# A change to a kernel

A Trainium2 kernel in raw Bass. Each change is traced through the code before it is run; then its result is given, and at the end why.

## The inputs

From the reference program:

~~~python
kernel_name = 'mk_decoder_postln_d1_seqx_r8_1399c3'
~~~

The reference program's inputs, by name, type and shape:

~~~text
x: float32 [4, 256, 256]
itok_BxS_13_99985: int32 [4, 256]
ctx_2048: float32 [4, 256, 256]
L0_attn_Wq: float32 [256, 256]
L0_attn_bq: float32 [256]
L0_attn_Wk: float32 [64, 256]
L0_attn_bk: float32 [64]
L0_attn_Wv: float32 [64, 256]
L0_attn_bv: float32 [64]
L0_attn_Wo: float32 [256, 256]
L0_attn_bo: float32 [256]
L0_ffn_ln1_w: float32 [256]
L0_ffn_ln2_w: float32 [256]
L0_ffn_Wq: float32 [256, 256]
L0_ffn_Wk: float32 [256, 256]
L0_ffn_Wv: float32 [256, 256]
L0_ffn_Wo: float32 [256, 256]
L0_ffn_A: float32 [256, 16]
L0_ffn_B: float32 [16, 1024]
L0_ffn_W_in_base: float32 [1024, 256]
L0_ffn_W_up_base: float32 [1024, 256]
L0_ffn_W_down: float32 [256, 1024]
~~~

## The kernel

This version passes the check below. Parts that the changes do not touch are left out, as marked.

~~~python
from contextlib import ExitStack
import numpy as np
import concourse.bass as bass
from concourse import mybir
P = 128
BATCHES, SEQ, D = 4, 256, 256
TOKENS = BATCHES * SEQ
TILES = TOKENS // P
HALF = 512
HALVES = TOKENS // HALF
HT = HALF // P
KT = D // P
HEADS, HD = 16, 16
KV_HEADS = 4
GROUP = 4
GROUPS = HEADS // GROUP
VW = 32
EXPERTS, EF = 4, 256
TOKENS_PER_EXPERT = 12500 // EXPERTS
FF = 1024
FT = FF // P
RANK = 16
MOD_SCALE = 0.1
LN_EPS, RMS_EPS = 1e-5, 1e-6
SM_SCALE = HD ** -0.5
MASKED = -1e30
PARTS = 3
RUNS = [3, 2, 1]
STACK = HD * sum(RUNS)
AHEAD = 6
BUFFERS = 3
DMA_DONE = 16
COPIES = 3
WIDE = 3 * D
F32, F32R, BF16, I32 = mybir.dt.float32, mybir.dt.float32r, mybir.dt.bfloat16, mybir.dt.int32
ALU = mybir.AluOpType
ACT = mybir.ActivationFunctionType
AX = mybir.AxisListType.X
ONES_PAIR = float(np.array([0x3F803F80], np.uint32).view(np.float32)[0])
RING = {"PROJ": 1, "V": 1, "S": 1, "MAXT": 1, "ST": 1, "YT": 1, "WO": 1, "TR": 2, "HID": 1, "MOD": 1,
        "WOA": 1}
def make_plan():
    plan, later = [], []
    def add(*step):
        plan.append(step)
    def one_later():
        if later:
            add(*later.pop(0))
    def flush():
        while later:
            one_later()
    def units(a, u):
        if a == 0:
            return [("PROJ", 0, u, "k", 0), ("PROJ", 0, u, "q", 0), ("PROJ", 0, u, "q", 1)]
        return [("PROJ", 1, u, w, m) for m in range(KT) for w in "kq"]
    def norm_steps(*kinds_at):
        return [(kind, *at) for at in kinds_at for kind in ("RSTD", "NORM")]
    def attend(a, fill):
        order = [(b, g) for b in range(BATCHES) for g in range(GROUPS)]
        ahead = order[AHEAD:]
        projected = max([t for t in fill if ("PROJ", a, 1, "q", 1) in fill[t]], default=-1) + 1
        maxima, turns = [], []
        for t in range(len(order) + 1):
            if maxima:
                add("MAXT", a, maxima.pop())
            for _ in range(2):
                at = len(order) - len(ahead)
                if ahead and at <= t + AHEAD and (at < len(order) // 2 or t > projected):
                    b, g = ahead.pop(0)
                    add("S", a, b, g)
                    if g == GROUPS - 1:
                        maxima.append(b)
            if t < len(order):
                add("ST", a, *order[t])
            if turns:
                add(*turns[0])
                if turns.pop()[3]:
                    later.extend(after(a, order[t - 2][0]))
            if t:
                b, g = order[t - 1]
                add("PV", a, b, g)
                if g % 2:
                    add("EVAC", a, b, g // 2)
                    turns.append(("TURN", a, b, g // 2))
            one_later()
            for step in fill.get(t, ()):
                add(*step)
        later.extend(turns + after(a, BATCHES - 1))
    def after(a, b):
        if a == 0:
            return [("YT", a, b), ("WO", a, b), *norm_steps(("ln1", b))]
        return [("YT", a, b), ("MOD", a, b)]
    for step in units(0, 0):
# ... lines 94 to 106 left out
    attend(0, {**{4 + 2 * e: [("SPLIT", "ctx", e)] for e in range(EXPERTS)}, 12: [("TR", "x1", 0)]})
    add("HID", "moe", 0, 0)
    one_later()
    one_later()
    add("MULT", "moe", 0, 0)
    add("HID", "moe", 0, 1)
    one_later()
    one_later()
    one_later()
    add("MULT", "moe", 0, 1)
    add("DOWN", "moe", 0, 0)
    add("HID", "moe", 0, 2)
    add("MULT", "moe", 0, 2)
    add("DOWN", "moe", 0, 1)
    add("TR", "x1", 1)
    add("HID", "moe", 0, 3)
    add("MULT", "moe", 0, 3)
    add("DOWN", "moe", 0, 2)
    add("HID", "moe", 1, 0)
    add("DOWN", "moe", 0, 3)
    add("RSTD", "ln2", 0)
    add("MULT", "moe", 1, 0)
    add("NORM", "ln2", 0)
    add("HID", "moe", 1, 1)
    add("MULT", "moe", 1, 1)
# ... lines 132 to 136 left out
    first = units(1, 0)
# ... lines 138 to 159 left out
    add(*second[0])
    add(*second[1])
    attend(1, {0: [second[2]], 1: [second[3]], 2 * GROUPS: [("V", 1, 1)],
               4 * GROUPS - 1: [("SPLIT", "x", 0), ("SPLIT", "w", 0), ("SPLIT_B",), ("SPLIT", "w", 1)]})
    for u in range(HALVES):
        for f in range(FT):
            add("HID", "ffn", u, f)
            add("MULT", "ffn", u, f)
            if u == 0 and f + 2 < FT:
                add("SPLIT", "w", f + 2)
            if (u, f) == (0, FT // 2):
                add("SPLIT", "x", 1)
            one_later()
            if f:
                add("DOWN", "ffn", u, f - 1)
        add("DOWN", "ffn", u, FT - 1)
        later.extend(norm_steps(("ln3", u)) + [("OUT", u)])
    flush()
    return plan
PLAN = make_plan()
def count_steps():
    nth, ring, seen, filled, released = {}, {}, {}, [0, 0], [0, 0]
    for step in PLAN:
        kind = step[0]
        seen[kind] = seen.get(kind, 0) + 1
        nth[step] = seen[kind]
        if kind in RING:
            slot = sum(filled) % 2
            filled[slot] += 1
            ring[step] = (slot, filled[slot], released[slot])
            released[slot] += RING[kind]
    return nth, ring
NTH, RING_AT = count_steps()
def step_at(kind, n):
    return [s for s in PLAN if s[0] == kind][n - 1]
def rows_of(step):
    return KV_HEADS * HD if step[1] == 0 and step[3] == "k" else P
def step_count(kind, a):
    return sum(s[:2] == (kind, a) for s in PLAN)
def decoder_layer(nc, x_tok, x_feat, token_ids, ctx_t, wq1, bq1, wk1, bk1, wv1, bv1, wo1, bo1, ln1, ln2,
                  wq2, wk2, wv2, wo2, a_in, b_in, w_ffn, rope_in, out):
    with ExitStack() as ctx:
        def sb(name, shape, dt=F32):
            return ctx.enter_context(nc.sbuf_tensor(name, shape, dt))
        def psum(name, shape):
            return ctx.enter_context(nc.psum_tensor(name, shape, F32))
        starts = {}
        def sb_region(name, shape, dt=F32):
            t = sb(name, shape, dt)
            starts[name] = nc.sbuf_base - int(np.prod(shape[1:])) * mybir.dt.size(dt)
            return t
        def over(region, at, name, shape, dt=F32R):
            return nc.alloc_sbuf_tensor_at(name, shape, dt, offset=starts[region] + at)
        def sem(name):
            return ctx.enter_context(nc.semaphore(name))
        def dram(name, shape, dt):
            return nc.dram_tensor(name, shape, dt, kind="Internal").ap()
# ... lines 217 to 219 left out
        accs = [attn_out, turned_ps]
        xT = sb_region("xT", [P, KT, TOKENS])
        X = sb("X", [P, TILES, D])
        xn = sb("xn", [P, HT, D])
        ids = xn[:].rearrange("p t n -> p (t n)").bitcast(I32)
        xmT = sb("xmT", [P, KT, TOKENS])
        xhT = sb_region("xhT", [P, KT, TOKENS])
        full = sb("full", [P, 2, HALF])
        parts = sb("parts", [P, 2, PARTS, HALF], BF16)
        qs = sb_region("qs", [P, HALVES, HEADS, HALF], BF16)
        ks = sb_region("ks", [P, HALVES, HEADS, HALF], BF16)
# ... lines 231 to 256 left out
        ctx_sb = sb_region("ctx_sb", [P, EXPERTS * KT, EF])
# ... lines 258 to 267 left out
        kb = 1024
        x1_h = [over("xhT", 0, "x1_h0", [P, KT, HALF]), over("o_sb", 0, "x1_h1", [P, KT, HALF])]
        x1_l = [over("xhT", 4 * kb, "x1_l0", [P, KT, HALF]), over("yT", 0, "x1_l1", [P, KT, HALF])]
        hidden_h = [over("xT", 0, "hidden_h0", [P, 2 * HALF]), over("probs", 8 * kb, "hidden_h1", [P, 2 * HALF])]
        hidden_l = [over("xT", 4 * kb, "hidden_l0", [P, 2 * HALF]), over("probs", 12 * kb, "hidden_l1", [P, 2 * HALF])]
        w_raw = over("ctx_sb", 0, "w_raw", [P, FT, WIDE], F32)
        b_raw = over("masks", 0, "b_raw", [COPIES * RANK, FF], F32)
        w_h, w_l = over("ks", 0, "w_h", [P, FT, WIDE]), over("qs", 0, "w_l", [P, FT, WIDE])
        xh_h, xh_l = over("ks", 24 * kb, "xh_h", [P, KT, TOKENS]), over("qs", 24 * kb, "xh_l", [P, KT, TOKENS])
        scratch = {s: dram("scratch_" + "_".join(map(str, s[1:])), (PARTS, rows_of(s), HALF), BF16)
                   for s in PLAN if s[0] == "PROJ"}
        m_scratch = [dram(f"m_scratch{a}", (PARTS, BATCHES, 2 * HEADS, P), BF16) for a in range(2)]
        slot_full = [sem(f"slot_full{i}") for i in range(2)]
        slot_free = [sem(f"slot_free{i}") for i in range(2)]
        in_k1, in_q1, in_rope, in_v1, in_x2, in_x, in_ids, in_attn, in_ctx, in_attn2, in_ffn = (
            sem(n) for n in ("in_k1", "in_q1", "in_rope", "in_v1", "in_x2", "in_x", "in_ids", "in_attn", "in_ctx", "in_attn2",
                             "in_ffn"))
        consts_ready = sem("consts_ready")
        masks_ready, v_cleared, ones_ready = sem("masks_ready"), sem("v_cleared"), sem("ones_ready")
        bias_added = sem("bias_added")
        one_ready, split_done = sem("one_ready"), sem("split_done")
        parts_stored = {s: sem("parts_stored_" + "_".join(map(str, s[1:]))) for s in PLAN if s[0] == "PROJ"}
        stacked = {s: sem("stacked_" + "_".join(map(str, s[1:]))) for s in PLAN if s[0] == "PROJ"}
# ... lines 291 to 296 left out
        z_ready, var_ready, rstd_ready, norm_ready, xn_ready, x2_ready = (
            sem(n) for n in ("z_ready", "var_ready", "rstd_ready", "norm_ready", "xn_ready", "x2_ready"))
        high_done, low_done, x1_high, hidden_ready, mod_ready = (
            sem(n) for n in ("high_done", "low_done", "x1_high", "hidden_ready", "mod_ready"))
        b_ready = sem("b_ready")
        silu_ready, masked_ready, down_done = (sem(n) for n in ("silu_ready", "masked_ready", "down_done"))
        out_stored = sem("out_stored")
        pool_chain, dve_chain = sem("pool_chain"), sem("dve_chain")
        def slot_of(step):
            return slots[RING_AT[step][0]]
        def filled(eng, step):
            slot, value, _ = RING_AT[step]
            eng.wait_ge(slot_full[slot], value)
        def release(ins, step):
            ins.then_inc(slot_free[RING_AT[step][0]], 1)
        def released(eng, step, by=None):
            slot, _, before = RING_AT[step]
            eng.wait_ge(slot_free[slot], before + (by or RING[step[0]]))
        def chained(eng, semaphore):
            count = [0]
            def link(ins):
                count[0] += 1
                ins.then_inc(semaphore, 1)
                eng.wait_ge(semaphore, count[0])
            return link
        def split_parts(step):
            _, what, i = step
            if what == "ctx":
                return tuple(t[:, KT * i:KT * (i + 1), :] for t in (ctx_sb, ctx_h, ctx_l))
            if what == "w":
                return tuple(t[:, i, :] for t in (w_raw, w_h, w_l))
            return tuple(t[:, :, cols_of(i)] for t in (xhT, xh_h, xh_l))
        def norm_tiles(kind, i):
            return range(2 * i, 2 * i + 2) if kind == "ln1" else range(HT * i, HT * i + HT)
        def cols_of(u):
            return slice(HALF * u, HALF * (u + 1))
        def stack(eng, step):
            _, a, u, w, m = step
            n = NTH[step]
            rows = rows_of(step)
            eng.wait_ge(split_done, n)
            eng.dma_start(scratch[step].rearrange("t p n -> p t n"), parts[0:rows, n % 2]) \
                .then_inc(parts_stored[step], DMA_DONE)
            eng.wait_ge(parts_stored[step], DMA_DONE)
            if a == 1:
                filled(eng, ("ST", 0, BATCHES - 1, GROUPS - 1))
            heads = rows // HD
            dst = (qs if w == "q" else ks)[:, u, P // HD * m:P // HD * m + heads, :].rearrange("p h n -> p (h n)")
            src = scratch[step].rearrange("t (d h) n -> (t d) (h n)", h=heads)
            row = 0
            for run in RUNS:
                first = 0 if w == "q" else PARTS - run
                eng.dma_start(dst[row:row + HD * run], src[HD * first:HD * (first + run)]) \
                    .then_inc(stacked[step], DMA_DONE)
                row += HD * run
        block = ctx.enter_context(nc.Block())
        @block.sync
        def _(sp):
            sp.dma_start(wk1_sb[:], wk1).then_inc(in_k1, DMA_DONE)
            sp.dma_start(xT[:, :, 0:HALF], x_feat[:, :, 0:HALF]).then_inc(in_k1, DMA_DONE)
            sp.dma_start(wq1_sb[:], wq1).then_inc(in_q1, DMA_DONE)
            def stack_maxima(step):
                _, a, b = step
                n = NTH[step]
                released(sp, step)
                sp.dma_start(m_scratch[a][:, b].rearrange("t r n -> r t n"), max_parts[:, n % 2]) \
                    .then_inc(max_stored, DMA_DONE)
                sp.wait_ge(max_stored, DMA_DONE * n)
                for qt in range(2):
                    c = SEQ * (b % 2) + P * qt
                    sp.dma_start(qs[STACK:STACK + PARTS, b // 2, :, c:c + P],
                                 m_scratch[a][:, b, HEADS * qt:HEADS * (qt + 1), :]) \
                        .then_inc(max_stacked[step], DMA_DONE)
            for step in PLAN:
                if step[0] == "PROJ":
                    stack(sp, step)
                if step == ("ST", 0, 1, 0):
                    sp.dma_start(ctx_sb[:], ctx_t).then_inc(in_ctx, DMA_DONE)
                    for dst, src in ((ln1_sb, ln1), (ln2_sb, ln2), (wq2_sb, wq2), (wk2_sb, wk2), (wv2_sb, wv2)):
                        sp.dma_start(dst[:], src).then_inc(in_attn2, DMA_DONE)
                if step[0] == "MAXT":
                    stack_maxima(step)
                if step[0] == "ST" and step[1] == 1 and 6 <= GROUPS * step[2] + step[3] < 6 + FT:
                    f = GROUPS * step[2] + step[3] - 6
                    if f == 0:
                        sp.wait_ge(down_done, NTH["DOWN", "moe", 1, EXPERTS - 1])
                        for i in range(COPIES):
                            sp.dma_start(b_raw[RANK * i:RANK * (i + 1), :], b_in).then_inc(in_ffn, DMA_DONE)
                    sp.dma_start(w_raw[:, f, :], w_ffn[:, f, :]).then_inc(in_ffn, DMA_DONE)
                if step[0] == "OUT":
                    u = step[1]
                    sp.wait_ge(norm_ready, NTH["NORM", "ln3", u] - HALVES)
                    sp.dma_start(out[:, HT * u:HT * (u + 1), :], X[:, HT * u:HT * (u + 1), :]) \
                        .then_inc(out_stored, DMA_DONE)
            sp.wait_ge(out_stored, DMA_DONE * HALVES)
        @block.gpsimd
        def _(pool):
            link = chained(pool, pool_chain)
# ... lines 395 to 407 left out
            link(pool.memset(v[:], 0.0))
            pool.memset(v[:, :, HD:HD + 1], 1.0).then_inc(v_cleared, 1)
            pool.wait_ge(v_cleared, 1)
            pool.memset(ks[STACK:STACK + PARTS].rearrange("p u h n -> p (u h n)").bitcast(F32), ONES_PAIR) \
                .then_inc(ones_ready, 1)
            pool.wait_ge(ones_ready, 1)
            def expert_masks():
                pool.wait_ge(in_ids, DMA_DONE)
                at_least = masks[:, EXPERTS - 1, :]
                for e in range(EXPERTS - 1):
                    lo, hi = float(TOKENS_PER_EXPERT * e), float(TOKENS_PER_EXPERT * (e + 1))
                    link(pool.tensor_scalar(masks[:, e, :], ids[:], hi, None, ALU.is_lt))
                    if e:
                        link(pool.tensor_scalar(at_least, ids[:], lo, None, ALU.is_ge))
                        link(pool.tensor_tensor(masks[:, e, :], masks[:, e, :], at_least, ALU.mult))
                pool.tensor_scalar(at_least, ids[:], float(TOKENS_PER_EXPERT * (EXPERTS - 1)), None, ALU.is_ge) \
                    .then_inc(masks_ready, 1)
# ... lines 425 to 448 left out
                    for t in norm_tiles("ln2", step[1]):
# ... lines 450 to 462 left out
        def _(act):
# ... lines 464 to 475 left out
            for step in PLAN:
# ... lines 477 to 511 left out
                if kind == "TR":
# ... lines 513 to 520 left out
                    else:
                        act.wait_ge(in_attn2, 5 * DMA_DONE)
                        for k in (1, 0):
                            if k == 0:
# ... lines 525 to 530 left out
                if kind == "SPLIT":
                    if step[1] == "ctx":
                        act.wait_ge(in_ctx, DMA_DONE)
                    elif step[1] == "w":
                        act.wait_ge(in_ffn, (FT + COPIES) * DMA_DONE)
                    if step[1] != "ctx":
                        filled(act, ("ST", 1, BATCHES - 1, GROUPS - 1))
                    src, high, _ = split_parts(step)
                    act.activation(high, src, ACT.Copy).then_inc(high_done, 1)
                if kind == "HID":
                    n = NTH[step]
# ... lines 542 to 547 left out
                if kind == "MOD":
                    filled(act, step)
                    if NTH[step] > 1:
                        act.wait_ge(mod_ready, NTH[step] - 1)
                    act.activation(tanh[:], slot_of(step)[0:COPIES * RANK, 0:SEQ], ACT.Tanh).then_inc(tanh_ready, 1)
        @block.vector
        def _(dve):
# ... lines 555 to 587 left out
            def moments_of(step, tiles, eps, scale=None):
                for t in tiles:
                    ins = dve.bn_stats(stats[:, t, :], X[:, t, :])
                link(ins)
                for t in tiles:
                    ins = dve.bn_aggr(moments[:, t, :], stats[:, t, :])
                link(ins)
                s = slice(tiles[0], tiles[-1] + 1)
                dve.tensor_scalar(shifted[:, s], moments[:, s, 1], eps, None, ALU.add).then_inc(var_ready, 1)
            for step in PLAN:
# ... lines 598 to 658 left out
                if kind == "RSTD":
                    _, what, i = step
                    tiles = norm_tiles(what, i)
                    if what == "ln1":
                        moments_of(step, tiles, LN_EPS)
                    else:
                        dve.wait_ge(down_done, NTH["DOWN", "moe", i, EXPERTS - 1] if what == "ln2"
                                    else NTH["DOWN", "ffn", i, FT - 1])
                        if what == "ln3":
                            dve.wait_ge(x2_ready, i + 1)
                        for j in range(2):
                            xs = X[:, tiles[2 * j]:tiles[2 * j] + 2, :].rearrange("p t n -> p (t n)")
                            ins = dve.scalar_tensor_tensor(out=xs, in0=xs, scalar=1.0 if what == "ln2" else 2.0,
                                                           in1=accs[j][:], op0=ALU.mult, op1=ALU.add)
                        ins.then_inc(z_ready, 1)
                        dve.wait_ge(z_ready, i + 1 + (HALVES if what == "ln3" else 0))
                        moments_of(step, tiles, LN_EPS)
                if kind == "NORM":
# ... lines 677 to 688 left out
                    for t in norm_tiles(what, i):
                        ins = dve.tensor_scalar(X[:, t, :], X[:, t, :], moments[:, t, 0:1], rstd[:, t:t + 1],
                                                ALU.subtract, ALU.mult)
                    ins.then_inc(norm_ready, 1)
                if kind == "TR":
                    _, what, u = step
# ... lines 695 to 714 left out
                if kind == "MULT":
                    _, what, u, i = step
                    step, n = ("HID", what, u, i), NTH[step]
                    if n > 2:
                        dve.wait_ge(down_done, n - 2)
                    width = 2 * HALF if what == "moe" else HALF
                    h = silu[:, n % 2, 0:width]
# ... lines 722 to 728 left out
                        ins = dve.tensor_tensor(h, h, slot_of(step)[:, HALF:2 * HALF], ALU.mult)
                    release(ins, step)
                    released(dve, step)
                    high = hidden_h[n % 2][:, 0:width]
                    link(dve.tensor_copy(high, h))
                    dve.tensor_tensor(hidden_l[n % 2][:, 0:width], h, high.bitcast(F32), ALU.subtract) \
                        .then_inc(hidden_ready, 1)
                if kind == "SPLIT":
                    dve.wait_ge(high_done, NTH[step])
                    src, high, low = split_parts(step)
                    dve.tensor_tensor(low, src, high.bitcast(F32), ALU.subtract).then_inc(low_done, 1)
                if kind == "SPLIT_B":
                    dve.wait_ge(in_ffn, (FT + COPIES) * DMA_DONE)
                    link(dve.tensor_copy(b3[:], b_raw[:]))
                    last = slice((COPIES - 1) * RANK, COPIES * RANK)
                    dve.tensor_tensor(b3[last, :], b_raw[last, :], b3[last, :].bitcast(F32), ALU.subtract) \
                        .then_inc(b_ready, 1)
                if kind == "MOD":
                    _, a, b = step
# ... lines 748 to 761 left out
        def _(pe):
            mm = pe.matmul
            def split_mm(dst, operands, start=True, stop=True):
                passes = [(a, b) for a_h, a_l, b_h, b_l in operands for a, b in ((a_h, b_h), (a_h, b_l), (a_l, b_h))]
                for j, (a, b) in enumerate(passes):
                    ins = mm(dst, a, b, start=start and j == 0, stop=stop and j == len(passes) - 1,
                             skip_group_check=True)
                return ins
            def take(step):
                slot, _, before = RING_AT[step]
                if before:
                    pe.wait_ge(slot_free[slot], before)
                return slots[slot]
            def give(ins, step):
                ins.then_inc(slot_full[RING_AT[step][0]], 1)
# ... lines 777 to 809 left out
            def kv(a, h):
                return h if a else h // (HEADS // KV_HEADS)
# ... lines 812 to 836 left out
            def turn_maxima(step):
                n = NTH[step]
                dst = take(step)
                released(pe, ("S", step[1], step[2], GROUPS - 1))
                give(pe.transpose(dst[0:2 * HEADS, 0:P], neg_max[:, n % 2, :], ident[:]), step)
# ... lines 842 to 890 left out
            def turn_outputs(step):
                n = NTH[step]
                pe.wait_ge(evac_done, n)
                if n > 1:
                    pe.wait_ge(y_ready, n - 1)
                for qt in range(2):
                    for gg in range(2):
                        src = SEQ * gg + P * qt
                        dst = P * (2 * qt + gg)
                        ins = pe.transpose(turned_ps[:, dst:dst + P], o_sb[:, src:src + P], ident[:])
                ins.then_inc(turn_done, 1)
            def turn_y(step):
                _, a, b = step
                dst = take(step)
                pe.wait_ge(y_ready, NTH["TURN", a, b, 1])
                for k in range(KT):
                    for qt in range(2):
                        at = SEQ * k + P * qt
                        ins = pe.transpose(dst[:, at:at + P], y[:, qt, P * k:P * (k + 1)], ident[:])
                give(ins, step)
            def output_product(step):
                _, a, b = step
                dst = take(step)
                n = NTH["YT", a, b]
                released(pe, ("YT", a, b))
                pe.wait_ge(in_attn, 3 * DMA_DONE)
                for qt in range(2):
                    for k in range(KT):
                        ins = mm(dst[:, D * qt:D * (qt + 1)], yT[:, n % 2, k, P * qt:P * (qt + 1)], wo1_sb[:, k, :],
                                 start=k == 0, stop=k == KT - 1)
                give(ins, step)
# ... lines 922 to 934 left out
            def fold(step):
                dst = take(step)
                pe.wait_ge(in_attn, 3 * DMA_DONE)
                for m in range(KT):
                    for k in range(KT):
                        ins = mm(dst[:, COPIES * RANK * m:COPIES * RANK * (m + 1)], wo2_sb[:, k, P * m:P * (m + 1)], a_sb[:, k, :],
                                 start=k == 0, stop=k == KT - 1)
                give(ins, step)
            def turn_tokens(step):
                _, what, u = step
                dst = take(step)
                if what == "x1":
                    pe.wait_ge(norm_ready, NTH["NORM", "ln1", 2 * u + 1])
                else:
                    pe.wait_ge(xn_ready, u + 1)
# ... lines 950 to 955 left out
            def hidden_products(step):
                _, what, u, i = step
                dst = take(step)
                if what == "moe":
                    if i == 0:
                        released(pe, ("TR", "x1", u))
                    pe.wait_ge(low_done, NTH["SPLIT", "ctx", i])
                    for f in range(2):
                        ins = split_mm(dst[:, HALF * f:HALF * (f + 1)],
                                       [(ctx_h[:, KT * i + k, P * f:P * (f + 1)], ctx_l[:, KT * i + k, P * f:P * (f + 1)],
                                         x1_h[u][:, k, :], x1_l[u][:, k, :]) for k in range(KT)])
                else:
                    if i == 0:
                        pe.wait_ge(mod_ready, NTH["MOD", 1, 2 * u + 1])
                        pe.wait_ge(b_ready, 1)
                    if u == 0 or i == 0:
                        pe.wait_ge(low_done, NTH["SPLIT", "w", i] if u == 0 else NTH["SPLIT", "x", 1])
                    c = cols_of(u)
                    for half, side in enumerate((0, KT * P)):
                        if half == 0:
                            mm(dst[:, 0:HALF], b3[:, P * i:P * (i + 1)], modT[:, c], start=True, stop=False,
                               skip_group_check=True)
                        ins = split_mm(dst[:, HALF * half:HALF * (half + 1)],
                                       [(w_h[:, i, side + P * k:side + P * (k + 1)],
                                         w_l[:, i, side + P * k:side + P * (k + 1)],
                                         xh_h[:, k, c], xh_l[:, k, c]) for k in range(KT)], start=half == 1)
                give(ins, step)
            def down_product(step):
# ... lines 984 to 986 left out
                if i == 0:
                    if what == "moe":
                        if u == 0:
                            pe.wait_ge(evac_done, NTH["EVAC", 0, BATCHES - 1, 1])
                            pe.wait_ge(y_ready, NTH["TURN", 0, BATCHES - 1, 1])
                        else:
                            pe.wait_ge(z_ready, 1)
                    elif u == 0:
                        pe.wait_ge(evac_done, NTH["EVAC", 1, BATCHES - 1, 1])
                        pe.wait_ge(y_ready, NTH["TURN", 1, BATCHES - 1, 1])
                    else:
                        pe.wait_ge(z_ready, HALVES + 1)
                ktiles, last = (2, EXPERTS - 1) if what == "moe" else (1, FT - 1)
                for k in range(ktiles):
                    for t in range(HT):
                        at = HALF * k + P * t
                        if what == "moe":
                            rhs = ctx_h[:, ktiles * i + k, :], ctx_l[:, ktiles * i + k, :]
                        else:
                            rhs = w_h[:, i, 2 * D:WIDE], w_l[:, i, 2 * D:WIDE]
                        ins = split_mm(accs[t // 2][:, D * (t % 2):D * (t % 2 + 1)],
                                       [(hidden_h[n % 2][:, at:at + P], hidden_l[n % 2][:, at:at + P], *rhs)],
                                       start=i == 0 and k == 0 and t % 2 == 0, stop=i == last and k == ktiles - 1)
                ins.then_inc(down_done, 1)
            parts_of = {"PROJ": project, "V": values, "S": scores, "MAXT": turn_maxima, "ST": scores_turned,
                        "PV": weigh_values, "TURN": turn_outputs, "YT": turn_y, "WO": output_product,
                        "MOD": modulation, "WOA": fold, "TR": turn_tokens, "HID": hidden_products,
# ... lines 1014 to 1017 left out
def rope_tables():
    inv = np.float32(10000.0) ** (np.float32(-2.0) * np.arange(HD // 2, dtype=np.float32) / np.float32(HD))
    theta = np.arange(SEQ, dtype=np.float32)[:, None] * inv[None, :].astype(np.float32)
    table = (np.cos(theta) + np.sin(theta)).T.astype(np.float32)
    tables = np.zeros((P, 2, SEQ), np.float32)
    tables[:, 0] = np.repeat(np.tile(table, (2, 1)), P // HD, axis=0)
    tables[0:KV_HEADS * HD, 1] = np.repeat(np.tile(table, (2, 1)), KV_HEADS, axis=0)
    return tables
def kernel(**inputs):
# ... lines 1027 to 1029 left out
    def by_place(a):
        heads = min(P, a.shape[0]) // HD
        return a.reshape(-1, heads, HD, *a.shape[1:]).swapaxes(1, 2).reshape(a.shape)
    def weight(name, order=lambda a: a):
        w = order(g[name])
        return w.T.reshape(-1, P, w.shape[0]).transpose(1, 0, 2)
    def columns(a):
        return a.reshape(-1, P).T
    def by_hidden_tile(name):
        return weight(name).reshape(P, KT, FT, P).transpose(0, 2, 1, 3).reshape(P, FT, KT * P)
    x = g["x"].reshape(TOKENS, D)
    arrays = {
# ... lines 1042 to 1052 left out
        "a_in": np.tile(g["L0_ffn_A"].reshape(KT, P, RANK).transpose(1, 0, 2), (1, 1, COPIES)),
        "b_in": g["L0_ffn_B"],
        "w_ffn": np.concatenate([by_hidden_tile("L0_ffn_W_in_base"), by_hidden_tile("L0_ffn_W_up_base"),
                                 weight("L0_ffn_W_down")], axis=2),
# ... lines 1057 to 1060 left out
    for name, a in arrays.items():
        a = arrays[name] = np.ascontiguousarray(a)
        args.append(nc.dram_tensor(name, a.shape, mybir.dt.from_np(a.dtype), kind="ExternalInput").ap())
    args.append(nc.dram_tensor("out", (P, TILES, D), F32, kind="ExternalOutput").ap())
# ... lines 1065 to 1068 left out
~~~

## The check

Each version is built for the chip and then run in the instruction-level simulator with its race detector on. The run must end, and the outputs must be finite and agree with the reference within bounds. A version can fail by a data race, a semaphore race, a deadlock, NaN or inf, wrong values, a read of memory that it has not written, or a refusal by the build. The simulator fills memory that was never written with NaN and refuses most reads of bytes that still belong to an earlier tile.

## Change 1, to the kernel above

~~~diff
--- before.py
+++ after.py
@@ -29,6 +29,7 @@
 STACK = HD * sum(RUNS)
 AHEAD = 6
 BUFFERS = 3
+EARLY = 2
 DMA_DONE = 16
 COPIES = 3
 WIDE = 3 * D
@@ -107,15 +108,15 @@
     attend(0, {**{4 + 2 * e: [("SPLIT", "ctx", e)] for e in range(EXPERTS)}, 12: [("TR", "x1", 0)]})
     add("HID", "moe", 0, 0)
     one_later()
-    one_later()
+    add("HID", "moe", 0, 1)
     add("MULT", "moe", 0, 0)
-    add("HID", "moe", 0, 1)
-    one_later()
-    one_later()
     one_later()
     add("MULT", "moe", 0, 1)
     add("DOWN", "moe", 0, 0)
+    one_later()
+    one_later()
     add("HID", "moe", 0, 2)
+    one_later()
     add("MULT", "moe", 0, 2)
     add("DOWN", "moe", 0, 1)
     add("TR", "x1", 1)
@@ -124,8 +125,8 @@
     add("DOWN", "moe", 0, 2)
     add("HID", "moe", 1, 0)
     add("DOWN", "moe", 0, 3)
+    add("MULT", "moe", 1, 0)
     add("RSTD", "ln2", 0)
-    add("MULT", "moe", 1, 0)
     add("NORM", "ln2", 0)
     add("HID", "moe", 1, 1)
     add("MULT", "moe", 1, 1)
@@ -160,20 +161,31 @@
     add(*second[0])
     add(*second[1])
     attend(1, {0: [second[2]], 1: [second[3]], 2 * GROUPS: [("V", 1, 1)],
-               4 * GROUPS - 1: [("SPLIT", "x", 0), ("SPLIT", "w", 0), ("SPLIT_B",), ("SPLIT", "w", 1)]})
-    for u in range(HALVES):
-        for f in range(FT):
-            add("HID", "ffn", u, f)
-            add("MULT", "ffn", u, f)
-            if u == 0 and f + 2 < FT:
-                add("SPLIT", "w", f + 2)
-            if (u, f) == (0, FT // 2):
-                add("SPLIT", "x", 1)
+               11: [("SPLIT", "x", 0)], 12: [("SPLIT_B",)],
+               13: [("SPLIT", "w", 0)], 14: [("SPLIT", "w", 1)]})
+    tiles = [(u, f) for u in range(HALVES) for f in range(FT)]
+    for i, (u, f) in enumerate(tiles):
+        add("HID", "ffn", u, f)
+        add("MULT", "ffn", u, f)
+        if u == 0 and f + EARLY < FT:
+            add("SPLIT", "w", f + EARLY)
+        one_later()
+        if i:
+            add("DOWN", "ffn", *tiles[i - 1])
+        if (u, f) == (0, FT // 2):
+            add("SPLIT", "x", 1)
+        if (u, f) == (1, 0):
+            for kinds in (("RSTD", "NORM"), ("OUT",)):
+                for pair in range(2):
+                    later.extend((kind, "ln3", pair) for kind in kinds)
             one_later()
-            if f:
-                add("DOWN", "ffn", u, f - 1)
-        add("DOWN", "ffn", u, FT - 1)
-        later.extend(norm_steps(("ln3", u)) + [("OUT", u)])
+    add("DOWN", "ffn", *tiles[-1])
+    flush()
+    for pair in (2, 3):
+        add("RSTD", "ln3", pair)
+    for pair in (2, 3):
+        add("NORM", "ln3", pair)
+        add("OUT", "ln3", pair)
     flush()
     return plan
 PLAN = make_plan()
@@ -222,7 +234,7 @@
         X = sb("X", [P, TILES, D])
         xn = sb("xn", [P, HT, D])
         ids = xn[:].rearrange("p t n -> p (t n)").bitcast(I32)
-        xmT = sb("xmT", [P, KT, TOKENS])
+        xmT = sb_region("xmT", [P, KT, TOKENS])
         xhT = sb_region("xhT", [P, KT, TOKENS])
         full = sb("full", [P, 2, HALF])
         parts = sb("parts", [P, 2, PARTS, HALF], BF16)
@@ -272,16 +284,21 @@
         hidden_l = [over("xT", 4 * kb, "hidden_l0", [P, 2 * HALF]), over("probs", 12 * kb, "hidden_l1", [P, 2 * HALF])]
         w_raw = over("ctx_sb", 0, "w_raw", [P, FT, WIDE], F32)
         b_raw = over("masks", 0, "b_raw", [COPIES * RANK, FF], F32)
-        w_h, w_l = over("ks", 0, "w_h", [P, FT, WIDE]), over("qs", 0, "w_l", [P, FT, WIDE])
-        xh_h, xh_l = over("ks", 24 * kb, "xh_h", [P, KT, TOKENS]), over("qs", 24 * kb, "xh_l", [P, KT, TOKENS])
+        w_l = over("ctx_sb", 0, "w_l", [P, FT, WIDE])
+        w_early, w_late = over("xmT", 0, "w_early", [P, EARLY, WIDE]), over("ks", 0, "w_late", [P, FT - EARLY, WIDE])
+        w_h = [w_early[:, f, :] if f < EARLY else w_late[:, f - EARLY, :] for f in range(FT)]
+        xh_h, xh_l = over("xT", 0, "xh_h", [P, KT, TOKENS]), over("xhT", 0, "xh_l", [P, KT, TOKENS])
+        ffn_hidden_h = [over("qs", 4 * kb * i, f"ffn_hidden_h{i}", [P, HALF]) for i in range(2)]
+        ffn_hidden_l = [over("qs", 4 * kb * i + 2 * kb, f"ffn_hidden_l{i}", [P, HALF]) for i in range(2)]
         scratch = {s: dram("scratch_" + "_".join(map(str, s[1:])), (PARTS, rows_of(s), HALF), BF16)
                    for s in PLAN if s[0] == "PROJ"}
         m_scratch = [dram(f"m_scratch{a}", (PARTS, BATCHES, 2 * HEADS, P), BF16) for a in range(2)]
         slot_full = [sem(f"slot_full{i}") for i in range(2)]
         slot_free = [sem(f"slot_free{i}") for i in range(2)]
-        in_k1, in_q1, in_rope, in_v1, in_x2, in_x, in_ids, in_attn, in_ctx, in_attn2, in_ffn = (
+        in_k1, in_q1, in_rope, in_v1, in_x2, in_x, in_ids, in_attn, in_ctx, in_attn2, in_b = (
             sem(n) for n in ("in_k1", "in_q1", "in_rope", "in_v1", "in_x2", "in_x", "in_ids", "in_attn", "in_ctx", "in_attn2",
-                             "in_ffn"))
+                             "in_b"))
+        in_w = [sem(f"in_w{f}") for f in range(FT)]
         consts_ready = sem("consts_ready")
         masks_ready, v_cleared, ones_ready = sem("masks_ready"), sem("v_cleared"), sem("ones_ready")
         bias_added = sem("bias_added")
@@ -298,7 +315,7 @@
             sem(n) for n in ("z_ready", "var_ready", "rstd_ready", "norm_ready", "xn_ready", "x2_ready"))
         high_done, low_done, x1_high, hidden_ready, mod_ready = (
             sem(n) for n in ("high_done", "low_done", "x1_high", "hidden_ready", "mod_ready"))
-        b_ready = sem("b_ready")
+        b_ready, pair_done = sem("b_ready"), sem("pair_done")
         silu_ready, masked_ready, down_done = (sem(n) for n in ("silu_ready", "masked_ready", "down_done"))
         out_stored = sem("out_stored")
         pool_chain, dve_chain = sem("pool_chain"), sem("dve_chain")
@@ -324,37 +341,40 @@
             if what == "ctx":
                 return tuple(t[:, KT * i:KT * (i + 1), :] for t in (ctx_sb, ctx_h, ctx_l))
             if what == "w":
-                return tuple(t[:, i, :] for t in (w_raw, w_h, w_l))
+                return w_raw[:, i, :], w_h[i], w_l[:, i, :]
             return tuple(t[:, :, cols_of(i)] for t in (xhT, xh_h, xh_l))
+        def hidden_parts(what, n):
+            pair = (hidden_h, hidden_l) if what == "moe" else (ffn_hidden_h, ffn_hidden_l)
+            return pair[0][n % 2], pair[1][n % 2]
         def norm_tiles(kind, i):
-            return range(2 * i, 2 * i + 2) if kind == "ln1" else range(HT * i, HT * i + HT)
+            return range(HT * i, HT * i + HT) if kind == "ln2" else range(2 * i, 2 * i + 2)
         def cols_of(u):
             return slice(HALF * u, HALF * (u + 1))
-        def stack(eng, step):
-            _, a, u, w, m = step
-            n = NTH[step]
-            rows = rows_of(step)
-            eng.wait_ge(split_done, n)
-            eng.dma_start(scratch[step].rearrange("t p n -> p t n"), parts[0:rows, n % 2]) \
-                .then_inc(parts_stored[step], DMA_DONE)
-            eng.wait_ge(parts_stored[step], DMA_DONE)
-            if a == 1:
-                filled(eng, ("ST", 0, BATCHES - 1, GROUPS - 1))
-            heads = rows // HD
-            dst = (qs if w == "q" else ks)[:, u, P // HD * m:P // HD * m + heads, :].rearrange("p h n -> p (h n)")
-            src = scratch[step].rearrange("t (d h) n -> (t d) (h n)", h=heads)
-            row = 0
-            for run in RUNS:
-                first = 0 if w == "q" else PARTS - run
-                eng.dma_start(dst[row:row + HD * run], src[HD * first:HD * (first + run)]) \
-                    .then_inc(stacked[step], DMA_DONE)
-                row += HD * run
         block = ctx.enter_context(nc.Block())
         @block.sync
         def _(sp):
             sp.dma_start(wk1_sb[:], wk1).then_inc(in_k1, DMA_DONE)
             sp.dma_start(xT[:, :, 0:HALF], x_feat[:, :, 0:HALF]).then_inc(in_k1, DMA_DONE)
             sp.dma_start(wq1_sb[:], wq1).then_inc(in_q1, DMA_DONE)
+            def store_parts(step):
+                n = NTH[step]
+                sp.wait_ge(split_done, n)
+                sp.dma_start(scratch[step].rearrange("t p n -> p t n"), parts[0:rows_of(step), n % 2]) \
+                    .then_inc(parts_stored[step], DMA_DONE)
+            def stack(step):
+                _, a, u, w, m = step
+                sp.wait_ge(parts_stored[step], DMA_DONE)
+                if a == 1:
+                    filled(sp, ("ST", 0, BATCHES - 1, GROUPS - 1))
+                heads = rows_of(step) // HD
+                dst = (qs if w == "q" else ks)[:, u, P // HD * m:P // HD * m + heads, :].rearrange("p h n -> p (h n)")
+                src = scratch[step].rearrange("t (d h) n -> (t d) (h n)", h=heads)
+                row = 0
+                for run in RUNS:
+                    first = 0 if w == "q" else PARTS - run
+                    sp.dma_start(dst[row:row + HD * run], src[HD * first:HD * (first + run)]) \
+                        .then_inc(stacked[step], DMA_DONE)
+                    row += HD * run
             def stack_maxima(step):
                 _, a, b = step
                 n = NTH[step]
@@ -369,7 +389,11 @@
                         .then_inc(max_stacked[step], DMA_DONE)
             for step in PLAN:
                 if step[0] == "PROJ":
-                    stack(sp, step)
+                    store_parts(step)
+                    if step[3] == "q":
+                        if step[:3] + ("k", step[4]) in NTH:
+                            stack(step[:3] + ("k", step[4]))
+                        stack(step)
                 if step == ("ST", 0, 1, 0):
                     sp.dma_start(ctx_sb[:], ctx_t).then_inc(in_ctx, DMA_DONE)
                     for dst, src in ((ln1_sb, ln1), (ln2_sb, ln2), (wq2_sb, wq2), (wk2_sb, wk2), (wv2_sb, wv2)):
@@ -381,14 +405,14 @@
                     if f == 0:
                         sp.wait_ge(down_done, NTH["DOWN", "moe", 1, EXPERTS - 1])
                         for i in range(COPIES):
-                            sp.dma_start(b_raw[RANK * i:RANK * (i + 1), :], b_in).then_inc(in_ffn, DMA_DONE)
-                    sp.dma_start(w_raw[:, f, :], w_ffn[:, f, :]).then_inc(in_ffn, DMA_DONE)
+                            sp.dma_start(b_raw[RANK * i:RANK * (i + 1), :], b_in).then_inc(in_b, DMA_DONE)
+                    sp.dma_start(w_raw[:, f, :], w_ffn[:, f, :]).then_inc(in_w[f], DMA_DONE)
                 if step[0] == "OUT":
-                    u = step[1]
-                    sp.wait_ge(norm_ready, NTH["NORM", "ln3", u] - HALVES)
-                    sp.dma_start(out[:, HT * u:HT * (u + 1), :], X[:, HT * u:HT * (u + 1), :]) \
+                    pair = step[2]
+                    sp.wait_ge(norm_ready, NTH["NORM", "ln3", pair] - HALVES)
+                    sp.dma_start(out[:, 2 * pair:2 * pair + 2, :], X[:, 2 * pair:2 * pair + 2, :]) \
                         .then_inc(out_stored, DMA_DONE)
-            sp.wait_ge(out_stored, DMA_DONE * HALVES)
+            sp.wait_ge(out_stored, DMA_DONE * TILES // 2)
         @block.gpsimd
         def _(pool):
             link = chained(pool, pool_chain)
@@ -532,9 +556,11 @@
                     if step[1] == "ctx":
                         act.wait_ge(in_ctx, DMA_DONE)
                     elif step[1] == "w":
-                        act.wait_ge(in_ffn, (FT + COPIES) * DMA_DONE)
-                    if step[1] != "ctx":
-                        filled(act, ("ST", 1, BATCHES - 1, GROUPS - 1))
+                        act.wait_ge(in_w[step[2]], DMA_DONE)
+                        if step[2] < EARLY:
+                            filled(act, ("V", 1, 1))
+                        else:
+                            filled(act, ("ST", 1, BATCHES - 1, GROUPS - 1))
                     src, high, _ = split_parts(step)
                     act.activation(high, src, ACT.Copy).then_inc(high_done, 1)
                 if kind == "HID":
@@ -662,14 +688,18 @@
                     if what == "ln1":
                         moments_of(step, tiles, LN_EPS)
                     else:
-                        dve.wait_ge(down_done, NTH["DOWN", "moe", i, EXPERTS - 1] if what == "ln2"
-                                    else NTH["DOWN", "ffn", i, FT - 1])
-                        if what == "ln3":
-                            dve.wait_ge(x2_ready, i + 1)
-                        for j in range(2):
-                            xs = X[:, tiles[2 * j]:tiles[2 * j] + 2, :].rearrange("p t n -> p (t n)")
+                        if what == "ln2":
+                            dve.wait_ge(down_done, NTH["DOWN", "moe", i, EXPERTS - 1])
+                        else:
+                            if i % 2 == 0:
+                                dve.wait_ge(pair_done, i // 2 + 1)
+                            else:
+                                dve.wait_ge(down_done, NTH["DOWN", "ffn", i // 2, FT - 1])
+                            dve.wait_ge(x2_ready, i // 2 + 1)
+                        for t in tiles[::2]:
+                            xs = X[:, t:t + 2, :].rearrange("p t n -> p (t n)")
                             ins = dve.scalar_tensor_tensor(out=xs, in0=xs, scalar=1.0 if what == "ln2" else 2.0,
-                                                           in1=accs[j][:], op0=ALU.mult, op1=ALU.add)
+                                                           in1=accs[t // 2 % 2][:], op0=ALU.mult, op1=ALU.add)
                         ins.then_inc(z_ready, 1)
                         dve.wait_ge(z_ready, i + 1 + (HALVES if what == "ln3" else 0))
                         moments_of(step, tiles, LN_EPS)
@@ -729,16 +759,20 @@
                         ins = dve.tensor_tensor(h, h, slot_of(step)[:, HALF:2 * HALF], ALU.mult)
                     release(ins, step)
                     released(dve, step)
-                    high = hidden_h[n % 2][:, 0:width]
-                    link(dve.tensor_copy(high, h))
-                    dve.tensor_tensor(hidden_l[n % 2][:, 0:width], h, high.bitcast(F32), ALU.subtract) \
+                    high, low = hidden_parts(what, n)
+                    if step == ("HID", "ffn", 0, 0):
+                        filled(dve, ("ST", 1, BATCHES - 1, GROUPS - 1))
+                    link(dve.tensor_copy(high[:], h))
+                    dve.tensor_tensor(low[:], h, high[:].bitcast(F32), ALU.subtract) \
                         .then_inc(hidden_ready, 1)
                 if kind == "SPLIT":
                     dve.wait_ge(high_done, NTH[step])
                     src, high, low = split_parts(step)
+                    if step[1] == "x":
+                        filled(dve, ("MOD", 1, 2 * step[2] + 1))
                     dve.tensor_tensor(low, src, high.bitcast(F32), ALU.subtract).then_inc(low_done, 1)
                 if kind == "SPLIT_B":
-                    dve.wait_ge(in_ffn, (FT + COPIES) * DMA_DONE)
+                    dve.wait_ge(in_b, COPIES * DMA_DONE)
                     link(dve.tensor_copy(b3[:], b_raw[:]))
                     last = slice((COPIES - 1) * RANK, COPIES * RANK)
                     dve.tensor_tensor(b3[last, :], b_raw[last, :], b3[last, :].bitcast(F32), ALU.subtract) \
@@ -968,15 +1002,17 @@
                     if i == 0:
                         pe.wait_ge(mod_ready, NTH["MOD", 1, 2 * u + 1])
                         pe.wait_ge(b_ready, 1)
-                    if u == 0 or i == 0:
-                        pe.wait_ge(low_done, NTH["SPLIT", "w", i] if u == 0 else NTH["SPLIT", "x", 1])
+                    if u == 0:
+                        pe.wait_ge(low_done, NTH["SPLIT", "w", i])
+                    elif i == 0:
+                        pe.wait_ge(low_done, NTH["SPLIT", "x", 1])
                     c = cols_of(u)
                     for half, side in enumerate((0, KT * P)):
                         if half == 0:
                             mm(dst[:, 0:HALF], b3[:, P * i:P * (i + 1)], modT[:, c], start=True, stop=False,
                                skip_group_check=True)
                         ins = split_mm(dst[:, HALF * half:HALF * (half + 1)],
-                                       [(w_h[:, i, side + P * k:side + P * (k + 1)],
+                                       [(w_h[i][:, side + P * k:side + P * (k + 1)],
                                          w_l[:, i, side + P * k:side + P * (k + 1)],
                                          xh_h[:, k, c], xh_l[:, k, c]) for k in range(KT)], start=half == 1)
                 give(ins, step)
@@ -995,18 +1031,21 @@
                         pe.wait_ge(evac_done, NTH["EVAC", 1, BATCHES - 1, 1])
                         pe.wait_ge(y_ready, NTH["TURN", 1, BATCHES - 1, 1])
                     else:
-                        pe.wait_ge(z_ready, HALVES + 1)
+                        pe.wait_ge(z_ready, HALVES + 2)
                 ktiles, last = (2, EXPERTS - 1) if what == "moe" else (1, FT - 1)
+                high, low = hidden_parts(what, n)
                 for k in range(ktiles):
                     for t in range(HT):
                         at = HALF * k + P * t
                         if what == "moe":
                             rhs = ctx_h[:, ktiles * i + k, :], ctx_l[:, ktiles * i + k, :]
                         else:
-                            rhs = w_h[:, i, 2 * D:WIDE], w_l[:, i, 2 * D:WIDE]
+                            rhs = w_h[i][:, 2 * D:WIDE], w_l[:, i, 2 * D:WIDE]
                         ins = split_mm(accs[t // 2][:, D * (t % 2):D * (t % 2 + 1)],
-                                       [(hidden_h[n % 2][:, at:at + P], hidden_l[n % 2][:, at:at + P], *rhs)],
+                                       [(high[:, at:at + P], low[:, at:at + P], *rhs)],
                                        start=i == 0 and k == 0 and t % 2 == 0, stop=i == last and k == ktiles - 1)
+                        if what == "ffn" and i == last and t == 1:
+                            ins.then_inc(pair_done, 1)
                 ins.then_inc(down_done, 1)
             parts_of = {"PROJ": project, "V": values, "S": scores, "MAXT": turn_maxima, "ST": scores_turned,
                         "PV": weigh_values, "TURN": turn_outputs, "YT": turn_y, "WO": output_product,
~~~

### Trace

1. The hunks in order:
- `EARLY = 2` is added.
- The moe opening is reordered: HID(0,1) comes before MULT(0,0), and the `one_later()` calls move.
- MULT(1,0) goes ahead of RSTD ln2 0.
- The SPLIT steps move to t = 11..14 of `attend(1)`.
- The ffn loop becomes one loop over 16 tiles. ln3 is done per pair of tiles (0..3), with OUT per pair.
- `xmT` becomes a region.
- `w_l` goes over ctx_sb, `w_h` over xmT and ks, `xh_h` over xT, `xh_l` over xhT, and the ffn hidden buffers over qs.
- `in_ffn` becomes `in_b` and `in_w[f]`; `pair_done` is added.
- `stack` is split into store and stack halves.
- The waits of SPLIT, MULT, RSTD and DOWN change; HID's `low_done` wait is only rewritten. DOWN ffn with u = 1 now waits for `z_ready` at `HALVES + 2`.

2. Moe opening. At the end of `attend(0)`, the four steps queued for b = 2 at t = 13 are drained by t = 16, so `later` is [TURN(0,3,1), YT, WO, RSTD, NORM]. The new order is HID00, TURN, HID01, MULT00, YT, MULT01, DOWN00, WO, RSTD, HID02, NORM, MULT02. The five `one_later()` calls empty the list before TR x1 1. In the ring, HID00 and HID01 take the two slots, and YT takes the first one again after MULT00 has released it. DOWN00 waits for EVAC(0,3,1) and TURN(0,3,1), both earlier in the plan. No cycle appears here.

3. MULT moe (1,0) has n = 5 and waits for `down_done` 3, which is DOWN(0,2). That DOWN comes before it. RSTD ln2 0 waits for DOWN(0,3), which PE issues without needing RSTD. This closes.

4. SP. `store_parts(k)` runs at k, and `stack` of k runs at the matching q. Each k at (a, u, m) has a q with the same m, in both unit lists. For a = 0, q with m = 1 has no k, and the `in NTH` test covers it. How the PROJ steps reuse `parts` is partly left out. The store still waits for `split_done`, and the stacking reads only scratch after `parts_stored`.

5. Overlays. `w_early` takes 2 × 768 × 4 = 6144 bytes of xmT's 8192. `w_late` takes 18432 bytes of ks's 32768. `w_l` coincides with `w_raw`, so DVE subtracts in place after ACT's copy (`high_done`). The ffn hidden buffers use 8 KiB of qs, and the first write comes after `filled(dve, ("ST", 1, BATCHES - 1, GROUPS - 1))`. `xh_l` overwrites xhT in place after the odd MOD of that half has filled. MOD(1,1) is drained at t = 10 and SPLIT x 0 stands at t = 11. MOD(1,3) is drained at i = 2 and SPLIT x 1 stands at i = 4. These are ordered by the printed lines.

6. Semaphores. Each `in_w[f]` gets one DMA and is awaited at 16. `in_b` gets three and is awaited at 48. OUT runs four times, and `DMA_DONE * TILES // 2` = 64 matches. Both kinds of DMA wait for the full count, as the Trainium skill's DMA page requires.

7. ffn loop, first trips. After `attend(1)`, `later` is [TURN(1,3,1), YT, MOD]. Trip i = 0 adds HID(0,0), MULT(0,0), SPLIT w 2, TURN. Trip i = 1 adds HID(0,1), MULT(0,1), SPLIT w 3, YT, DOWN(0,0). DOWN(0,0) waits for TURN(1,3,1), which is earlier in the plan. MULT(0,2) has n = 11 and waits for `down_done` 9, which is DOWN(0,0). MOD comes at i = 2, and `later` is then empty. HID(0,0) waits for `mod_ready` of MOD(1,1), long past.

8. Middle trip, i = 8, (u, f) = (1, 0). It adds HID(1,0), MULT(1,0), nothing from `later`, and DOWN(0,7). Then `later` is filled. The outer loop is over `kinds` and the inner over `pair`. The first `kinds` is ("RSTD", "NORM"), so pair 0 gives RSTD0, NORM0 and pair 1 gives RSTD1, NORM1. OUT0 and OUT1 follow. The `one_later()` inside the `if` takes RSTD0.

9. Trip i = 9 adds HID(1,1), MULT(1,1), NORM0, DOWN(1,0). Trip i = 10 adds HID(1,2), MULT(1,2), RSTD1, DOWN(1,1).

10. Question: does DOWN(1,0) wait for something that stands too late? PE runs `pe.wait_ge(z_ready, HALVES + 2)`, value 4. On DVE each RSTD of ln2 or ln3 does `ins.then_inc(z_ready, 1)` and then waits for its own number. ln2 gives 1 and 2, ln3 pair 0 gives `0 + 1 + 2` = 3, and pair 1 gives 4. So DOWN(1,0) cannot start before the RSTD1 addition on DVE.

11. DVE walks PLAN in order. Before RSTD1 it meets MULT(1,2). Its number is 8 moe + 8 ffn + 3 = 19, and `if n > 2: dve.wait_ge(down_done, n - 2)` waits for 17. `down_done` is incremented once per DOWN: 8 moe, then DOWN(0,0..7) up to 16, and DOWN(1,0) is the 17th. So MULT(1,2) waits for DOWN(1,0).

12. The cycle is PE at DOWN(1,0) → `z_ready` 4 → RSTD1 on DVE → behind MULT(1,2) on DVE → `down_done` 17 → DOWN(1,0). A wait on an engine's queue holds everything behind it, since each engine has one instruction stream. Could another engine supply the values? `down_done` is raised by DOWN on PE, and the DVE waits 3, 4 fix the meaning of `z_ready`. The same block shows a second way: PE issues HID(1,2) only after DOWN(1,0), while MULT(1,2) reads its slot.

13. Was this safe before? In the old order, one RSTD ln3 0 for the half covered both accumulators. It was taken by `one_later()` at (1,0), before DOWN(1,0) and before MULT(1,2). The new split into pairs puts NORM0 between the two RSTD steps. With one step drained per trip, RSTD1 slips one trip too far.

14. Remaining place: the tail. `pair_done` is raised on the t = 1 matmul of DOWN(u,7), and RSTD of an even pair waits for `i // 2 + 1`. RSTD0 would read accs[0], bank by bank apart from accs[1] if they are separate banks; the allocation lines are left out. This does not bear on the cycle.

15. Forecast. The moe reorder, overlays and counts trace clean. The cycle in step 12 does not depend on timing: every schedule reaches it in the second ffn half. DVE, PE and then the others should stop there, and nothing printed fails earlier.

Verdict before the run: it deadlocks (chance of passing: 3 in 100).

### Result

The version deadlocked.

~~~text
DeadlockException: Deadlock detected!
simulate(): machine quiescent with 43 timeline(s) still parked — deadlock:
  core 0 I-1435: parked on SemWait { wait: SyncWait { sync_type: semaphore, id: 189, ant_name: Some("down_done"), wait_mode: sem_ge_imm, wait_value: Some(17), wait_reg: None }, receive_overhead_ns: 11 }
  core 0 I-227: parked on SemWait { wait: SyncWait { sync_type: semaphore, id: 177, ant_name: Some("norm_ready"), wait_mode: sem_ge_imm, wait_value: Some(6), wait_reg: None }, receive_overhead_ns: 0 }
  core 0 I-3573: parked on SemWait { wait: SyncWait { sync_type: semaphore, id: 174, ant_name: Some("z_ready"), wait_mode: sem_ge_imm, wait_value: Some(4), wait_reg: None }, receive_overhead_ns: 29 }
~~~

## Trying a fix

Step 12 found it: `down_done` 17 is MULT(1,2) on DVE, `z_ready` 4 is DOWN(1,0) on PE, and `norm_ready` 6 is SP's OUT for pair 1. Of 43 timelines, three are printed. RSTD1 must precede MULT(1,2); relaxing `z_ready` would expose an unread accumulator.

~~~diff
--- before.py
+++ after.py
@@ -176,5 +176,5 @@
             add("SPLIT", "x", 1)
         if (u, f) == (1, 0):
-            for kinds in (("RSTD", "NORM"), ("OUT",)):
+            for kinds in (("RSTD",), ("NORM",), ("OUT",)):
                 for pair in range(2):
                     later.extend((kind, "ln3", pair) for kind in kinds)
~~~

RSTD0 drains at i = 8 and RSTD1 at i = 9, where it needs only `down_done` 16, so `z_ready` reaches 4 before MULT(1,2). NORM0, NORM1, OUT0 and OUT1 follow at i = 10 to 13, and all counts stay. The left-out NORM waits must allow two RSTD steps in a row; the tail already uses that order. A race or wrong value in the tail, hidden so far, is the remaining risk, and it looks small. Chance of passing: 86 in 100.

The patched version passed the check.

The run confirms that the deadlock is gone, with all outputs within bounds; the patched version was not run on a chip. The patch cures the fault: only the order of the queued steps changes, and each wait and count stays. It gives up the place of NORM0 before RSTD1, so NORM0 moves from i = 9 to i = 10. The rest of the change is kept, and the printed code shows no other place to mend.

## Why change 1 failed

The rule comes from the code: each engine walks `PLAN` in order, so a wait must be met by a step that no engine reaches only through that wait. Before the change, one RSTD for the whole half, taken before DOWN(1,0), protected these lines.

A chip would hang too (not run): the Trainium skill's page on hangs lists unsatisfiable semaphore waits as a cause.

The trace in hindsight. The forecast was right, by the real cause. Steps 8 to 12 decided it, and step 13 rightly names what protected the earlier kernel. Steps 4 and 14 touched left-out lines (the reuse of `parts`, the PSUM allocation) and said so. The pass of the patched version settles, for the simulator only, the doubts over the `stack` split and `pair_done`, which it keeps unchanged.

To carry over. When one step in a drained queue is split into several, list the merged plan trip by trip. Check that every step that a wait counts on stands, on its own engine, ahead of any step that needs the waiter's result, directly or through other waits.
